# Semaphore signalling and chain count for the third post-norm stage on the Vector engine

A Trainium2 kernel in raw Bass, reviewed for correctness before it was run.

## The reference

~~~python
import numpy as np
import jax
import jax.numpy as jnp
def _softmax(x, axis=-1):
    return jax.nn.softmax(x, axis=axis)
def _gelu(x):
    return jax.nn.gelu(x, approximate=True)
def _silu(x):
    return jax.nn.silu(x)
def _sigmoid(x):
    return jax.nn.sigmoid(x)
def _layernorm(x, axis=-1, eps=1e-05):
    m = jnp.mean(x, axis=axis, keepdims=True)
    v = jnp.var(x, axis=axis, keepdims=True)
    return (x - m) / jnp.sqrt(v + eps)
def _scatter_add(tgt, idx, src, axis=0):
    return tgt.at[idx].add(src)
def _segment_sum(src, seg, n):
    return jax.ops.segment_sum(src, seg, n)
kernel_name = 'mk_seq_postln_d2_jaxref_r8_34032a'
def setup_inputs(seed: int=0):
    np.random.seed(seed)
    _w = jnp.asarray
    def _L0_attn_setup():
        import jax, jax.numpy as jnp
        import numpy as np
        N_HEADS = 16
        key = jax.random.key(seed)
        k1, k2 = jax.random.split(key)
        B, N, D = (2, 256, 128)
        hidden_states = jax.random.normal(k1, (B, N, D), dtype=jnp.float32)
        std = 0.02 / np.sqrt(2.0 * 24 * D)
        queries_weight = jax.random.normal(k2, (D, D), dtype=jnp.float32) * std
        return {'hidden_states': hidden_states, 'queries_weight': queries_weight}
    _L0_attn_in = _L0_attn_setup()
    def _L0_ffn_setup():
        import jax, jax.numpy as jnp
        import numpy as np
        BLOCK = 16
        _GRID = jnp.array([0.0, 0.5, 1.0, 1.5, 2.0, 3.0, 4.0, 6.0], dtype=jnp.float32)
        _MID = jnp.array([0.25, 0.75, 1.25, 1.75, 2.5, 3.5, 5.0], dtype=jnp.float32)
        def fp4_quant_dequant(x):
            shape = x.shape
            xb = x.reshape(shape[:-1] + (shape[-1] // BLOCK, BLOCK))
            scale = jnp.max(jnp.abs(xb), axis=-1, keepdims=True) / 6.0
            scale = jnp.maximum(scale, jnp.float32(1e-12))
            xn = xb / scale
            idx = jnp.searchsorted(_MID, jnp.abs(xn))
            q = _GRID[idx] * jnp.sign(xn) * scale
            return q.reshape(shape)
        def fp4_linear(x, w):
            xq = fp4_quant_dequant(x)
            wq = fp4_quant_dequant(w)
            return jnp.einsum('bsk,nk->bsn', xq, wq)
        key = jax.random.key(seed)
        k1, k2, k3, k4 = jax.random.split(key, 4)
        H, I = (128, 352)
        x = jax.random.normal(k1, (4, 512, H), dtype=jnp.float32)
        w_gate = jax.random.normal(k2, (I, H), dtype=jnp.float32) * 0.02
        w_up = jax.random.normal(k3, (I, H), dtype=jnp.float32) * 0.02
        w_down = jax.random.normal(k4, (H, I), dtype=jnp.float32) * 0.02
        return {'x': x, 'w_gate': w_gate, 'w_up': w_up, 'w_down': w_down}
    _L0_ffn_in = _L0_ffn_setup()
    def _L1_attn_setup():
        import jax, jax.numpy as jnp
        import numpy as np
        B, S, D = (4, 256, 128)
        def _wkv(k, v, time_decay, u):
            w = -jnp.exp(time_decay)
            b, s, d = k.shape
            aa = jnp.zeros((b, d), k.dtype)
            bb = jnp.zeros((b, d), k.dtype)
            pp = jnp.full((b, d), -1e+30, k.dtype)
            def step(carry, kv):
                aa, bb, pp = carry
                kk, vv = kv
                ww = u + kk
                p = jnp.maximum(pp, ww)
                e1 = jnp.exp(pp - p)
                e2 = jnp.exp(ww - p)
                out = (e1 * aa + e2 * vv) / (e1 * bb + e2)
                ww2 = w + pp
                p2 = jnp.maximum(ww2, kk)
                e1b = jnp.exp(ww2 - p2)
                e2b = jnp.exp(kk - p2)
                return ((e1b * aa + e2b * vv, e1b * bb + e2b, p2), out)
            _, outs = jax.lax.scan(step, (aa, bb, pp), (k.transpose(1, 0, 2), v.transpose(1, 0, 2)))
            return outs.transpose(1, 0, 2)
        key = jax.random.key(seed)
        ks = jax.random.split(key, 10)
        s = 0.02
        return {'x': jax.random.normal(ks[0], (B, S, D), jnp.float32), 'time_mix_k': jax.random.uniform(ks[1], (1, 1, D), jnp.float32), 'time_mix_v': jax.random.uniform(ks[2], (1, 1, D), jnp.float32), 'time_mix_r': jax.random.uniform(ks[3], (1, 1, D), jnp.float32), 'time_decay': jax.random.normal(ks[4], (D,), jnp.float32) * 0.1, 'time_first': jax.random.normal(ks[5], (D,), jnp.float32) * 0.1, 'Wk': jax.random.normal(ks[6], (D, D), jnp.float32) * s, 'Wv': jax.random.normal(ks[7], (D, D), jnp.float32) * s, 'Wr': jax.random.normal(ks[8], (D, D), jnp.float32) * s, 'Wo': jax.random.normal(ks[9], (D, D), jnp.float32) * s}
    _L1_attn_in = _L1_attn_setup()
    def _L1_ffn_setup():
        import jax, jax.numpy as jnp
        import numpy as np
        B, S, DIM, FFN, E = (4, 256, 128, 512, 8)
        key = jax.random.key(seed)
        k0, k1, k2, k3 = jax.random.split(key, 4)
        scale = 0.02
        return {'hidden_states': jax.random.normal(k0, (B, S, DIM), jnp.float32), 'router_w': jax.random.normal(k1, (DIM, E), jnp.float32) * scale, 'router_b': jnp.zeros((E,), jnp.float32), 'w1': jax.random.normal(k2, (E, DIM, 2 * FFN), jnp.float32) * scale, 'w2': jax.random.normal(k3, (E, FFN, DIM), jnp.float32) * scale}
    _L1_ffn_in = _L1_ffn_setup()
    _d = {'L0_attn_hidden_states': _L0_attn_in['hidden_states'], 'L0_attn_queries_weight': _L0_attn_in['queries_weight'], 'L0_ffn_w_gate': _L0_ffn_in['w_gate'], 'L0_ffn_w_up': _L0_ffn_in['w_up'], 'L0_ffn_w_down': _L0_ffn_in['w_down'], 'L1_attn_time_mix_k': _L1_attn_in['time_mix_k'], 'L1_attn_time_mix_v': _L1_attn_in['time_mix_v'], 'L1_attn_time_mix_r': _L1_attn_in['time_mix_r'], 'L1_attn_time_decay': _L1_attn_in['time_decay'], 'L1_attn_time_first': _L1_attn_in['time_first'], 'L1_attn_Wk': _L1_attn_in['Wk'], 'L1_attn_Wv': _L1_attn_in['Wv'], 'L1_attn_Wr': _L1_attn_in['Wr'], 'L1_attn_Wo': _L1_attn_in['Wo'], 'L1_ffn_router_w': _L1_ffn_in['router_w'], 'L1_ffn_router_b': _L1_ffn_in['router_b'], 'L1_ffn_w1': _L1_ffn_in['w1'], 'L1_ffn_w2': _L1_ffn_in['w2']}
    _x0 = _d['L0_attn_hidden_states']
    _d['L0_attn_hidden_states'] = jax.random.normal(jax.random.fold_in(jax.random.key(seed), 1), (1, 2048, 128), dtype=_x0.dtype)
    del _x0
    return _d
def reference(L0_attn_hidden_states, L0_attn_queries_weight, L0_ffn_w_gate, L0_ffn_w_up, L0_ffn_w_down, L1_attn_time_mix_k, L1_attn_time_mix_v, L1_attn_time_mix_r, L1_attn_time_decay, L1_attn_time_first, L1_attn_Wk, L1_attn_Wv, L1_attn_Wr, L1_attn_Wo, L1_ffn_router_w, L1_ffn_router_b, L1_ffn_w1, L1_ffn_w2):
    def _L0_attn_ref(hidden_states, queries_weight):
        import jax, jax.numpy as jnp
        import numpy as np
        N_HEADS = 16
        B, N, D = hidden_states.shape
        H = N_HEADS
        hd = D // H
        q = (hidden_states @ queries_weight).reshape(B, N, H, hd).transpose(0, 2, 1, 3)
        xh = hidden_states.reshape(B, N, H, hd)
        k = xh.transpose(0, 2, 3, 1)
        v = xh.transpose(0, 2, 1, 3)
        pre_attn = jnp.tril(jnp.einsum('bhnd,bhdm->bhnm', q, k))
        attn = jnp.einsum('bhnm,bhmd->bhnd', pre_attn, v)
        return attn.transpose(0, 2, 1, 3).reshape(B, N, D)
    def _L0_ffn_ref(x, w_gate, w_up, w_down):
        import jax, jax.numpy as jnp
        import numpy as np
        BLOCK = 16
        _GRID = jnp.array([0.0, 0.5, 1.0, 1.5, 2.0, 3.0, 4.0, 6.0], dtype=jnp.float32)
        _MID = jnp.array([0.25, 0.75, 1.25, 1.75, 2.5, 3.5, 5.0], dtype=jnp.float32)
        def fp4_quant_dequant(x):
            shape = x.shape
            xb = x.reshape(shape[:-1] + (shape[-1] // BLOCK, BLOCK))
            scale = jnp.max(jnp.abs(xb), axis=-1, keepdims=True) / 6.0
            scale = jnp.maximum(scale, jnp.float32(1e-12))
            xn = xb / scale
            idx = jnp.searchsorted(_MID, jnp.abs(xn))
            q = _GRID[idx] * jnp.sign(xn) * scale
            return q.reshape(shape)
        def fp4_linear(x, w):
            xq = fp4_quant_dequant(x)
            wq = fp4_quant_dequant(w)
            return jnp.einsum('bsk,nk->bsn', xq, wq)
        gate = fp4_linear(x, w_gate)
        y = fp4_linear(x, w_up)
        h = jax.nn.silu(gate) * y
        return fp4_linear(h, w_down)
    def _L1_attn_ref(x, time_mix_k, time_mix_v, time_mix_r, time_decay, time_first, Wk, Wv, Wr, Wo):
        import jax, jax.numpy as jnp
        import numpy as np
        B, S, D = (4, 256, 128)
        def _wkv(k, v, time_decay, u):
            w = -jnp.exp(time_decay)
            b, s, d = k.shape
            aa = jnp.zeros((b, d), k.dtype)
            bb = jnp.zeros((b, d), k.dtype)
            pp = jnp.full((b, d), -1e+30, k.dtype)
            def step(carry, kv):
                aa, bb, pp = carry
                kk, vv = kv
                ww = u + kk
                p = jnp.maximum(pp, ww)
                e1 = jnp.exp(pp - p)
                e2 = jnp.exp(ww - p)
                out = (e1 * aa + e2 * vv) / (e1 * bb + e2)
                ww2 = w + pp
                p2 = jnp.maximum(ww2, kk)
                e1b = jnp.exp(ww2 - p2)
                e2b = jnp.exp(kk - p2)
                return ((e1b * aa + e2b * vv, e1b * bb + e2b, p2), out)
            _, outs = jax.lax.scan(step, (aa, bb, pp), (k.transpose(1, 0, 2), v.transpose(1, 0, 2)))
            return outs.transpose(1, 0, 2)
        shifted = jnp.concatenate([jnp.zeros_like(x[:, :1, :]), x[:, :-1, :]], axis=1)
        xk = x * time_mix_k + shifted * (1.0 - time_mix_k)
        xv = x * time_mix_v + shifted * (1.0 - time_mix_v)
        xr = x * time_mix_r + shifted * (1.0 - time_mix_r)
        k = jnp.einsum('bsd,ed->bse', xk, Wk)
        v = jnp.einsum('bsd,ed->bse', xv, Wv)
        r = jax.nn.sigmoid(jnp.einsum('bsd,ed->bse', xr, Wr))
        wkv = _wkv(k, v, time_decay, time_first)
        out = jnp.einsum('bsd,ed->bse', r * wkv, Wo)
        return out
    def _L1_ffn_ref(hidden_states, router_w, router_b, w1, w2):
        import jax, jax.numpy as jnp
        import numpy as np
        B, S, DIM, FFN, E = (4, 256, 128, 512, 8)
        b, s, d = hidden_states.shape
        x = hidden_states.reshape(-1, d)
        logits = x @ router_w + router_b
        route = jax.nn.softmax(logits, axis=1)
        max_prob = jnp.max(route, axis=1, keepdims=True)
        max_ind = jnp.argmax(route, axis=1)
        out = jnp.zeros_like(x)
        num_experts = w1.shape[0]
        for e in range(num_experts):
            h = x @ w1[e]
            a, g = jnp.split(h, 2, axis=1)
            y = jax.nn.silu(a) * g @ w2[e]
            out = jnp.where((max_ind == e)[:, None], y, out)
        out = out * max_prob
        return out.reshape(b, s, d)
    x = L0_attn_hidden_states
    x = _layernorm(x + _L0_attn_ref(x, L0_attn_queries_weight), axis=-1)
    x = _layernorm(x + _L0_ffn_ref(x, L0_ffn_w_gate, L0_ffn_w_up, L0_ffn_w_down), axis=-1)
    x = _layernorm(x + _L1_attn_ref(x, L1_attn_time_mix_k, L1_attn_time_mix_v, L1_attn_time_mix_r, L1_attn_time_decay, L1_attn_time_first, L1_attn_Wk, L1_attn_Wv, L1_attn_Wr, L1_attn_Wo), axis=-1)
    x = _layernorm(x + _L1_ffn_ref(x, L1_ffn_router_w, L1_ffn_router_b, L1_ffn_w1, L1_ffn_w2), axis=-1)
    return x
_drawn_inputs = setup_inputs
def setup_inputs(seed=0):
    import zlib
    import numpy as np
    out = dict(_drawn_inputs(seed))
    spreads = {'L1_ffn_router_b': (0.0, 0.8)}
    factors = {'L0_ffn_w_gate': 5.26,
     'L0_ffn_w_up': 4.805,
     'L0_ffn_w_down': 4.792,
     'L1_attn_time_mix_k': 8.0,
     'L1_attn_time_mix_v': 8.0,
     'L1_attn_time_mix_r': 8.0,
     'L1_attn_time_decay': 8.0,
     'L1_attn_time_first': 8.0,
     'L1_attn_Wk': 8.0,
     'L1_attn_Wv': 4.113,
     'L1_attn_Wr': 8.0,
     'L1_attn_Wo': 4.205,
     'L1_ffn_router_w': 8.0,
     'L1_ffn_w1': 8.0,
     'L1_ffn_w2': 8.0}
    for name, (base, spread) in spreads.items():
        noise = np.random.default_rng([zlib.crc32(name.encode()), seed]).standard_normal(out[name].shape)
        drawn = base * np.exp(spread * noise) if base else spread * noise
        out[name] = jnp.asarray(drawn.astype(out[name].dtype))
    for name, factor in factors.items():
        out[name] = (out[name] * factor).astype(out[name].dtype)
    return out
~~~

## The kernel before

This version deadlocked:

~~~text
DeadlockException: Deadlock detected!
simulate(): machine quiescent with 43 timeline(s) still parked — deadlock:
  core 0 I-1906: parked on SemWait { wait: SyncWait { sync_type: semaphore, id: 174, ant_name: Some("r_mm"), wait_mode: sem_ge_imm, wait_value: Some(2), wait_reg: None }, receive_overhead_ns: 4 }
  core 0 I-2632: parked on SemWait { wait: SyncWait { sync_type: semaphore, id: 135, ant_name: Some("sum_mm"), wait_mode: sem_ge_imm, wait_value: Some(4), wait_reg: None }, receive_overhead_ns: 11 }
  core 0 I-325: parked on SemWait { wait: SyncWait { sync_type: semaphore, id: 137, ant_name: Some("mv_a"), wait_mode: sem_ge_reg, wait_value: None, wait_reg: Some("Pool_tmp_301") }, receive_overhead_ns: 35 }
  core 0 I-327: parked on DeviceAcquire { device: Engine { engine: Pool, component: WAIT_STAGE }, role: OTHER, parts: DeviceParts { mask: 65535, mode: 0 } }
  core 0 I-329: parked on DeviceAcquire { device: Engine { engine: Pool, component: WAIT_STAGE }, role: OTHER, parts: DeviceParts { mask: 65535, mode: 0 } }
  core 0 I-331: parked on DeviceAcquire { device: Engine { engine: Pool, component: WAIT_STAGE }, role: OTHER, parts: DeviceParts { mask: 65535, mode: 0 } }
  core 0 I-829: parked on DeviceAcquire { device: Engine { engine: PE, component: WAIT_STAGE }, role: OTHER, parts: DeviceParts { mask: 65535, mode: 0 } }
[cut]
~~~

Parts that the change does not touch are left out, as marked.

~~~python
from contextlib import ExitStack
import concourse.bass as bass
from concourse import mybir
F32 = mybir.dt.float32
BF16 = mybir.dt.bfloat16
U32 = mybir.dt.uint32
I32 = mybir.dt.int32
ALU = mybir.AluOpType
ACT = mybir.ActivationFunctionType
AX = mybir.AxisListType
P = 128
D = 128
HEADS, HD = 16, 8
SUB = 2
TT = SUB * P
I_FF = 352
QB = 16
F_CHUNKS = [(0, 128), (128, 128), (256, 96)]
E_N, FFN = 8, 512
FC = FFN // P
EPS = 1e-5
HALF_BITS = 0.5
EXP_MASK = 0x7F800000
ROUND_MAGIC = 1.5 * 2.0 ** 22
TIES_DOWN = 1.0 - 2.0 ** -22
ROW = D + 4
COL_PROB, COL_TOKEN = D, D + 1
class Chain:
    def __init__(self, eng, sem, per_tile):
        self.eng, self.sem, self.per_tile, self.n, self.last = eng, sem, per_tile, 0, None
# ... lines 31 to 44 left out
def mk_seq(nc, a):
    x_in, out = a["hidden_states"], a["out"]
    N = x_in.shape[0]
    TILES = N // TT
    COLS = N // P
    BLOCKS = COLS + E_N - 1
    SLOTS = BLOCKS * P
    with ExitStack() as ctx:
        def sb(name, shape, dt=F32):
            return ctx.enter_context(nc.sbuf_tensor(name, shape, dt))
        def sem(name):
            return ctx.enter_context(nc.semaphore(name))
        bank = [ctx.enter_context(nc.psum_tensor(f"bank{i}", [P, 512], F32)) for i in range(8)]
        TZ_LO, TZ_HI, BANK_A, BANK_END, BANK_GATE, BANK_UP, BANK_IN, BANK_MID = bank
# ... lines 59 to 70 left out
        NWB = (6 * D + I_FF) // QB
# ... lines 72 to 93 left out
        HALF = HD // 2
# ... lines 95 to 120 left out
        rb = sb("rb", [P, SUB, D])
        x2 = [sb(f"x2_{i}", [P, SUB, D]) for i in range(2)]
        x2T = [sb(f"x2T_{i}", [D, TT + 1]) for i in range(2)]
        ppkv = [sb(f"ppkv_{i}", [D, 3, TT + 1]) for i in range(2)]
# ... lines 125 to 175 left out
        slots_dram = nc.dram_tensor("slots_dram", [SLOTS, ROW], F32).ap()
        S = {n: sem(n) for n in (
# ... lines 178 to 183 left out
            "rb_ready", "mv_b", "rs_b", "x2_ready",
            "c1_act", "c2_dve", "c2_pool", "c2_act", "x2T_mm", "x2T_ready", "kv_mm", "kv_ready", "r_mm", "tr_ready", "pp_ready",
            "arg_out_ready", "arg_st_ready", "e_ready", "in_ready", "frac_ready", "wkv_ready", "y_ready", "o_mm",
            "rc_ready", "mv_c", "rs_c", "x3_ready", "x3T_mm", "x3T_ready", "lg_mm", "lg_done",
            "x3_kept0", "x3_kept1",
            "r_dve", "r_act", "r_top", "r_exp", "r_onehot", "rank_mm", "slots_made", "rows_made", "dispatched",
# ... lines 190 to 206 left out
        LAG = {"A1": 0, "A2": 1, "B1": 1, "B2": 2, "C1": 2, "C2": 3}
        ROUNDS = TILES + max(LAG.values())
# ... lines 209 to 292 left out
        def _(gp):
# ... lines 294 to 312 left out
            gp.wait_ge(S["consts"], 4)
            a1_chain = Chain(gp, S["a1_pool"], 3)
            a2_chain = Chain(gp, S["a2_pool"], 1)
            b1_chain = Chain(gp, S["b1_pool"], 2)
            b2_chain = Chain(gp, S["b2_pool"], 2)
            c2_chain = Chain(gp, S["c2_pool"], 2)
            chains = {"A1": a1_chain, "A2": a2_chain, "B1": b1_chain, "B2": b2_chain, "C2": c2_chain}
            def rstd(chain, k):
                chain.did(gp.tensor_tensor(ve[k][:, :], mv[k][:, :, 1], eps2[:, :], ALU.add))
                chain.after()
                chain.did(gp.tensor_tensor(rs[k][:, :], ve[k][:, :], minus_half[:, :], ALU.pow), S["rs_" + k])
# ... lines 324 to 345 left out
            def b_round_x(t, par):
                gp.wait_ge(S["qx"], t + 1)
                b1_chain.did(gp.tensor_tensor(qw1[:, :], qv1[:, :], qm1[:, :], ALU.add))
                b1_chain.after()
                b1_chain.did(gp.tensor_tensor(qw1[:, :], qw1[:, :], qm1[:, :], ALU.subtract))
# ... lines 351 to 394 left out
            ], lambda part, t: chains[part].tile(t) if part in chains else None)
# ... lines 396 to 409 left out
            def inverse(b, par):
                gp.wait_ge(S["mv_d"], b + 1)
                gp.tensor_tensor(ve["d"][:, par:par + 1], mv["d"][:, par, 1:2], eps2[:, 0:1], ALU.add).then_inc(S["d_pool"], 1)
                gp.wait_ge(S["d_pool"], b + 1)
                gp.tensor_tensor(rs["d"][:, par:par + 1], ve["d"][:, par:par + 1], minus_half[:, 0:1], ALU.pow).then_inc(S["rs_d"], 1)
# ... lines 415 to 429 left out
        def _(pe):
# ... lines 431 to 459 left out
            def a_sum(s):
                def step(t, par):
                    pe.wait_ge(prod_ready[s], t + 1)
                    if s == 0:
                        pe.wait_ge(S["mask_ready"], t + 1)
                        tiles_done(pe, S["rc_ready"], t - 3)
                    o = BANK_END[:, s * P:(s + 1) * P]
                    for i in range(HD):
# ... lines 468 to 499 left out
            def b_down(t, par):
                pe.wait_ge(hT_ready[1], t + 1)
                tiles_done(pe, S["ra_ready"], t + 1)
                tiles_done(pe, S["rc_ready"], t - 2)
                for s in range(SUB):
                    for c, (f0, fn) in enumerate(F_CHUNKS):
# ... lines 506 to 508 left out
            def c_transpose(t, par):
                pe.wait_ge(S["x2_ready"], t + 1)
                tiles_done(pe, S["xqT_ready"], t + 1)
                for s in range(SUB):
                    mm = pe.transpose(BANK_IN[:, s * P:(s + 1) * P], x2[par][:, s, :], ident[:, :])
                mm.then_inc(S["x2T_mm"], 1)
            def mix(o, w, par):
# ... lines 516 to 567 left out
            H_BANKS = [(bank[0], bank[1]), (bank[3], bank[4])]
            BANK_XT, BANK_HT, BANK_Y = bank[5], bank[6], bank[7]
# ... lines 570 to 611 left out
        def _(act):
            a2_chain = Chain(act, S["a2_act"], 4)
            b2_chain = Chain(act, S["b2_act"], 6)
            c1_chain = Chain(act, S["c1_act"], 1)
            c2_chain = Chain(act, S["c2_act"], 7)
            chains = {"A2": a2_chain, "B2": b2_chain, "C1": c1_chain, "C2": c2_chain}
            def normalise(chain, k, t, src, dst, done):
                act.wait_ge(S["mv_" + k], t + 1)
                chain.did(act.activation(neg_mean[k][:, :], mv[k][:, :, 0], ACT.Copy, scale=-1.0))
                act.wait_ge(S["rs_" + k], t + 1)
                chain.after()
                for s in range(SUB):
                    chain.did(act.activation(shift[k][:, s:s + 1], neg_mean[k][:, s:s + 1], ACT.Identity, scale=rs[k][:, s:s + 1]))
                chain.after()
                for s in range(SUB):
                    chain.did(act.activation(dst[:, s, :], src[:, s, :], ACT.Identity, scale=rs[k][:, s:s + 1],
                                             bias=shift[k][:, s:s + 1]), None if s == 0 else done)
            def a_xT(t, par):
                act.wait_ge(S["xT_mm"], t + 1)
                tiles_done(act, S["qq_mm"], t - 1)
                act.activation(xT[:, :], BANK_A[:, 0:TT], ACT.Copy).then_inc(S["xT_ready"], 1)
            def a_qq(t, par):
                act.wait_ge(S["qq_mm"], t + 1)
                tiles_done(act, S["sum_mm"], t - 1)
                act.activation(qq[:, :], BANK_A[:, :], ACT.Copy).then_inc(S["qq_ready"], 1)
            def a_out(t, par):
                tiles_done(act, S["rb_ready"], t - 2)
                normalise(a2_chain, "a", t, ra, x1[par], S["x1_ready"])
            def b_xqT(t, par):
                act.wait_ge(S["xqT_mm"], t + 1)
                tiles_done(act, gu_mm[1], t - 1)
                act.activation(xqT[:, :], BANK_IN[:, 0:TT], ACT.Copy).then_inc(S["xqT_ready"], 1)
            def b_tanh(s):
                def step(t, par):
                    act.wait_ge(gu_mm[s], t + 1)
                    tiles_done(act, h_ready[s], t - 1)
                    act.activation(th[:, s, :], BANK_GATE[:, 0:I_FF], ACT.Tanh, scale=0.5).then_inc(th_ready[s], 1)
                return step
            def b_hT(s):
                def step(t, par):
                    act.wait_ge(hT_mm[s], t + 1)
                    tiles_done(act, S["down_mm"], t - 1)
                    b2_chain.did(act.activation(hT[:, s, 0:2, :].rearrange("p c n -> p (c n)"), BANK_MID[:, 0:2 * P], ACT.Copy))
                    b2_chain.did(act.activation(hT[0:96, s, 2, :], BANK_MID[0:96, 2 * P:3 * P], ACT.Copy), hT_ready[s])
                return step
            def b_out(t, par):
                tiles_done(act, S["rc_ready"], t - 2)
                normalise(b2_chain, "b", t, rb, x2[par], S["x2_ready"])
            def c_x2T(t, par):
                act.wait_ge(S["x2T_mm"], t + 1)
                c1_chain.did(act.activation(x2T[par][:, 0:1], x2T[1 - par][:, TT:TT + 1], ACT.Copy))
                c1_chain.did(act.activation(x2T[par][:, 1:TT + 1], BANK_IN[:, 0:TT], ACT.Copy), S["x2T_ready"])
            def c_kv(t, par):
                act.wait_ge(S["kv_mm"], t + 1)
                tiles_done(act, S["in_ready"], t - 2)
                c1_chain.did(act.activation(ppkv[par][:, 1:3, 0:TT], BANK_IN[:, :].rearrange("p (w n) -> p w n", w=2),
                                            ACT.Copy), S["kv_ready"])
            def c_r(t, par):
                act.wait_ge(S["r_mm"], t + 1)
                tiles_done(act, S["y_ready"], t - 1)
                c1_chain.did(act.activation(tr[:, :], BANK_IN[:, 0:TT], ACT.Tanh, scale=0.5), S["tr_ready"])
            def c_exp(t, par):
                act.wait_ge(S["arg_out_ready"], t + 1)
                act.wait_ge(S["arg_st_ready"], t + 1)
                c2_chain.did(act.activation(e_out[:, :], arg_out[:, 0, :], ACT.Exp))
                c2_chain.did(act.activation(in_out[:, 1, :], arg_out[:, 1, :], ACT.Exp, bias=first[:, :]))
                c2_chain.did(act.activation(e_st[:, :], arg_st[:, 0, :], ACT.Exp, bias=w_decay[:, :]))
                c2_chain.did(act.activation(in_st[:, 1, :], arg_st[:, 1, :], ACT.Exp), S["e_ready"])
            def c_out(t, par):
                act.wait_ge(x3_kept[par], t * 8 + 8 * (2 - par))
                normalise(c2_chain, "c", t, rc, x3[par], S["x3_ready"])
            def c_x3T(t, par):
                act.wait_ge(S["x3T_mm"], t + 1)
                c2_chain.did(act.activation(x3T[:, :], BANK_MID[:, 0:TT], ACT.Copy), S["x3T_ready"])
            def c_lg(t, par):
                act.wait_ge(S["lg_mm"], t + 1)
                c2_chain.did(act.activation(logits[:, bass.ds(t * SUB, SUB), :].rearrange("p c e -> p (c e)"),
                                            BANK_MID[:, 0:SUB * E_N], ACT.Copy), S["lg_done"])
            def prepare_weights():
                act.wait_ge(S["w_loaded"], 16 * N_W_LOADS)
                act.activation(decay_exp[:, :], decay[:, :], ACT.Exp).then_inc(S["decay_made"], 1)
                act.activation(wo_half[:, :], wo[:, :], ACT.Copy, scale=0.5).then_inc(S["w_folded"], 1)
                act.wait_ge(S["decay_made"], 1)
                act.activation(w_decay[:, :], decay_exp[:, :], ACT.Copy, scale=-1.0).then_inc(S["decay_made"], 1)
                act.wait_ge(S["mixes_made"], 1)
                for w in range(3):
                    act.activation(w_cur[:, w, :], w_kvr[:, w, :], ACT.Identity, scale=mixes[:, w:w + 1]).then_inc(S["w_folded"], 1)
                    act.activation(w_prev[:, w, :], w_kvr[:, w, :], ACT.Identity, scale=anti_mixes[:, w:w + 1]).then_inc(S["w_folded"], 1)
                act.wait_ge(S["w_transposed"], 1)
                for g in range(2):
                    act.activation(w_gu[:, g, :], [BANK_GATE, BANK_UP][g][:, 0:I_FF], ACT.Copy).then_inc(S["w_ready"], 1)
                act.activation(w_dn[:, 0:2, :].rearrange("p c n -> p (c n)"), BANK_MID[:, 0:2 * P], ACT.Copy, scale=0.5).then_inc(S["w_ready"], 1)
                act.activation(w_dn[0:96, 2, :], BANK_MID[0:96, 2 * P:3 * P], ACT.Copy, scale=0.5).then_inc(S["w_ready"], 1)
            pipeline(act, [
                ("A1", a_xT), ("B2", b_hT(0)), ("A2", a_out), ("B2", b_hT(1)), ("C2", c_exp), ("A1", a_qq),
                ("B1", b_xqT), ("B1", b_tanh(0)), ("B2", b_out), ("C1", c_x2T), ("B1", b_tanh(1)),
                ("C1", c_kv), ("C2", c_out), ("C1", c_r), ("C2", c_x3T), ("C2", c_lg),
            ], lambda part, t: chains[part].tile(t) if part in chains else None, after_first=prepare_weights)
            act.wait_ge(S["r_top"], 1)
            act.activation(el[:, :, :], eq[:, :, :], ACT.Exp).then_inc(S["r_exp"], 1)
            H_BANKS = [(bank[0], bank[1]), (bank[3], bank[4])]
            def up(b, par):
                act.wait_ge(S["xbT_mm"], b + 1)
                if not (isinstance(b, int) and b < 2):
                    act.wait_ge(S["h_mm"], b - 1)
                act.activation(xbT[par][:, :], bank[5][:, 0:P], ACT.Copy).then_inc(S["xbT_ready"], 1)
                act.wait_ge(S["h_mm"], b + 1)
                if not (isinstance(b, int) and b < 2):
                    act.wait_ge(S["hh_ready"], b - 1)
                act.activation(tha[par][:, :], H_BANKS[par][0][:, :], ACT.Tanh, scale=0.5).then_inc(S["tha_ready"], 1)
            def down(b):
                act.wait_ge(S["hhT_mm"], b + 1)
                if not (isinstance(b, int) and b < 1):
                    act.wait_ge(S["y_mm"], b)
                act.activation(hhT[:, :, :].rearrange("p c n -> p (c n)"), bank[6][:, :], ACT.Copy).then_inc(S["hhT_ready"], 1)
            up(0, 0)
            up(1, 1)
            down(0)
            up(2, 0)
            down(1)
            with act.Fori(0, (BLOCKS - 3) // 4) as i:
                b4 = i * 4 + 3
                for k in range(4):
                    up(b4 + k, (3 + k) % 2)
                    down(b4 + (k - 1))
            down(BLOCKS - 1)
        @block.vector
        def _(ve_):
            v = ve_
            a1_chain = Chain(v, S["a1_dve"], 9)
            b1_chain = Chain(v, S["b1_dve"], 13)
            b2_chain = Chain(v, S["b2_dve"], 4)
            c2_chain = Chain(v, S["c2_dve"], 12)
            chains = {"A1": a1_chain, "B1": b1_chain, "B2": b2_chain, "C2": c2_chain}
            def quantise(chain, src, n, sc, vv, mm, floor, last_sem=None):
                nb = n // QB
                chain.did(v.tensor_reduce(sc[:, 0, :], src.rearrange("p (b e) -> p b e", e=QB), AX.X, ALU.max,
                                          apply_absolute_value=True))
                chain.after()
                chain.did(v.tensor_scalar(sc[:, 1, :], sc[:, 0, :], 1.0 / 6.0, floor, ALU.mult, ALU.max))
                chain.after()
                chain.did(v.reciprocal(sc[:, 2, :], sc[:, 1, :]))
                chain.after()
                chain.did(v.scalar_tensor_tensor(
                    out=vv.rearrange("p (b e) -> p b e", e=QB), in0=src.rearrange("p (b e) -> p b e", e=QB),
                    scalar=TIES_DOWN, in1=sc[:, 2, :].unsqueeze(2).broadcast_to([P, nb, QB]), op0=ALU.mult, op1=ALU.mult))
                chain.after()
                chain.did(v.tensor_scalar(mm.bitcast(U32), vv.bitcast(U32), EXP_MASK, None, ALU.bitwise_and))
                chain.after()
                chain.did(v.tensor_scalar(mm, mm, 1.0, ROUND_MAGIC, ALU.max, ALU.mult), last_sem)
            def norm_stats(chain, k, src):
                for s in range(SUB):
                    chain.did(v.bn_stats(stats[k][:, s, :], src[:, s, :]))
                chain.after()
                chain.did(v.memset(carrier[:, :], 0.0))
                for s in range(SUB):
                    chain.did(v.bn_aggr(mv[k][:, s, :], stats[k][:, s, :]), None if s == 0 else S["mv_" + k])
            def a_state(t, par):
                v.wait_ge(S["xT_ready"], t + 1)
                tiles_done(v, S["mask_ready"], t - 1)
                a1_chain.did(v.tensor_tensor(state_mid[:, :], state[par][:, :], BANK_A[:, TT:TT + P], ALU.add))
                a1_chain.after()
                a1_chain.did(v.tensor_tensor(state[1 - par][:, :], state_mid[:, :], BANK_A[:, TT + P:TT + 2 * P], ALU.add), S["st_ready"])
            def a_prod(s):
                def step(t, par):
                    if s == 0:
                        v.wait_ge(S["qq_ready"], t + 1)
                    v.wait_ge(tz_mm[s], t + 1)
                    tiles_done(v, S["sum_mm"] if s else S["sum0_mm"], t - 1)
                    q = qq[:, s * P:(s + 1) * P].rearrange("p (h i) -> p i h", i=HD)
                    to = prod[s][:, :, :].rearrange("p i (h j) -> p i h j", j=HD)
                    top = TZ_LO[:, :].rearrange("p (i h j) -> p i h j", i=HALF, j=HD)
                    low = TZ_HI[:, 0:HALF * HEADS * HALF].rearrange("p (i h j) -> p i h j", i=HALF, j=HALF)
                    def scaled(i0, j0, nj, sums_ij):
                        return v.tensor_tensor(to[:, i0:i0 + HALF, :, j0:j0 + nj], sums_ij,
                                               q[:, i0:i0 + HALF, :].unsqueeze(3).broadcast_to([P, HALF, HEADS, nj]), ALU.mult)
                    a1_chain.did(scaled(0, 0, HD, top))
                    a1_chain.did(scaled(HALF, 0, HALF, top[:, :, :, HALF:HD].rearrange("p j h i -> p i h j")))
                    a1_chain.did(scaled(HALF, HALF, HALF, low), prod_ready[s])
                return step
            def a_norm(t, par):
                v.wait_ge(S["sum_mm"], t + 1)
                tiles_done(v, S["x1_ready"], t - 1)
                a1_chain.did(v.tensor_tensor(ra[:, :, :], BANK_END[:, 0:TT].rearrange("p (s d) -> p s d", s=SUB),
                                             xa[par][:, :, :], ALU.add), S["ra_ready"])
                a1_chain.after()
                norm_stats(a1_chain, "a", ra)
            def b_quant_x(t, par):
                v.wait_ge(S["x1_ready"], t + 1)
                tiles_done(v, S["xq_ready"], t - 1)
                quantise(b1_chain, x1[par][:, :, :].rearrange("p s d -> p (s d)"), TT, sc1, qv1[:, :], qm1[:, :], 1e-12, S["qx"])
            def b_gate(s):
                def step(t, par):
                    v.wait_ge(th_ready[s], t + 1)
                    b1_chain.did(v.scalar_tensor_tensor(out=ug[:, s, :], in0=th[:, s, :], scalar=1.0,
                                                       in1=BANK_GATE[:, 0:I_FF], op0=ALU.add, op1=ALU.mult))
                    b1_chain.after()
                    b1_chain.did(v.tensor_tensor(h2[:, s, :], ug[:, s, :], BANK_UP[:, 0:I_FF], ALU.mult), h_ready[s])
                return step
            def b_quant_h(t, par):
                b1_chain.after()
                tiles_done(v, S["hq_ready"], t - 1)
                quantise(b1_chain, h2[:, :, :].rearrange("p s f -> p (s f)"), SUB * I_FF, sc2, qv2[:, :], qm2[:, :], 2e-12)
                b1_chain.after()
                b1_chain.did(v.tensor_tensor(qw2[:, :], qv2[:, :], qm2[:, :], ALU.add), S["qh"])
            def b_norm(t, par):
                v.wait_ge(S["down_mm"], t + 1)
                tiles_done(v, S["x2_ready"], t - 1)
                b2_chain.did(v.tensor_tensor(rb[:, :, :], BANK_END[:, 0:TT].rearrange("p (s d) -> p s d", s=SUB),
                                            x1[par][:, :, :], ALU.add), S["rb_ready"])
                b2_chain.after()
                norm_stats(b2_chain, "b", rb)
            def c_peaks(t, par):
                v.wait_ge(S["kv_ready"], t + 1)
                cur, old = ppkv[par], ppkv[1 - par]
                c2_chain.did(v.tensor_copy(cur[:, 0, 0:1], old[:, 0, TT:TT + 1]))
                c2_chain.did(v.tensor_copy(sums[par][:, :, 0:1], sums[1 - par][:, :, TT:TT + 1]))
                c2_chain.after()
                c2_chain.did(v.tensor_tensor_scan(cur[:, 0, 1:TT + 1], w_decay_row[:, :], cur[:, 1, 0:TT], cur[:, 0, 0:1],
                                                 ALU.add, ALU.max), S["pp_ready"])
                c2_chain.after()
                c2_chain.did(v.scalar_tensor_tensor(out=peak[:, :], in0=cur[:, 1, 0:TT], scalar=first[:, 0:1],
                                                   in1=cur[:, 0, 0:TT], op0=ALU.add, op1=ALU.max))
                c2_chain.after()
                c2_chain.did(v.tensor_tensor(arg_out[:, :, :], cur[:, 0:2, 0:TT],
                                            peak[:, :].unsqueeze(1).broadcast_to([D, 2, TT]), ALU.subtract), S["arg_out_ready"])
            def c_sums(t, par):
                v.wait_ge(S["in_ready"], t + 1)
                for w in range(2):
                    c2_chain.did(v.tensor_tensor_scan(sums[par][:, w, 1:TT + 1], e_st[:, :], in_st[:, w, :],
                                                     sums[par][:, w, 0:1], ALU.mult, ALU.add))
                c2_chain.after()
                c2_chain.did(v.tensor_tensor(frac[:, :, :], sums[par][:, :, 0:TT],
                                            e_out[:, :].unsqueeze(1).broadcast_to([D, 2, TT]), ALU.mult))
                c2_chain.after()
                c2_chain.did(v.tensor_tensor(frac[:, :, :], frac[:, :, :], in_out[:, :, :], ALU.add))
                c2_chain.after()
                c2_chain.did(v.reciprocal(rden[:, :], frac[:, 1, :]), S["frac_ready"])
            def c_y(t, par):
                v.wait_ge(S["wkv_ready"], t + 1)
                v.wait_ge(S["tr_ready"], t + 1)
                c2_chain.did(v.scalar_tensor_tensor(out=yT[:, :], in0=tr[:, :], scalar=1.0, in1=wkv[:, :],
                                                   op0=ALU.add, op1=ALU.mult), S["y_ready"])
            def c_norm(t, par):
                v.wait_ge(S["o_mm"], t + 1)
                tiles_done(v, S["x3_ready"], t - 1)
                c2_chain.did(v.tensor_tensor(rc[:, :, :], BANK_END[:, 0:TT].rearrange("p (s d) -> p s d", s=SUB),
                                            x2[par][:, :, :], ALU.add))
                c2_chain.after()
                norm_stats(c2_chain, "c", rc)
            v.memset(state[0][:, :], 0.0).then_inc(S["w_padded"], 1)
            v.memset(w_raw[96:128, 2 * D:3 * D], 0.0).then_inc(S["w_padded"], 1)
            v.memset(w_raw[96:128, 5 * D:6 * D], 0.0).then_inc(S["w_padded"], 1)
            v.memset(w_decay_row[:, :], 0.0).then_inc(S["w_padded"], 1)
            v.memset(ones_bf[:, :], 1.0).then_inc(S["w_padded"], 1)
            v.memset(x2T[1][:, TT:TT + 1], 0.0).then_inc(S["w_padded"], 1)
            v.memset(ppkv[1][:, 0, TT:TT + 1], -1e30).then_inc(S["w_padded"], 1)
            v.memset(sums[1][:, :, TT:TT + 1], 0.0).then_inc(S["w_padded"], 1)
            v.memset(zero8[:, :], 0.0).then_inc(S["w_padded"], 1)
            v.wait_ge(S["w_padded"], 9)
            def quantise_weights():
                v.wait_ge(S["w_ffn_loaded"], 16 * N_FFN_LOADS)
                w_chain = Chain(v, S["w_quant_chain"], 9)
                w_chain.tile(0)
                quantise(w_chain, w_raw[:, :], 6 * D + I_FF, w_sc, w_v[:, :], w_m[:, :], 1e-12)
                w_chain.after()
                w_chain.did(v.tensor_tensor(w_v[:, :], w_v[:, :], w_m[:, :], ALU.add))
                w_chain.after()
                w_chain.did(v.tensor_tensor(w_v[:, :], w_v[:, :], w_m[:, :], ALU.subtract))
                w_chain.after()
                w_chain.did(v.tensor_tensor(
                    w_raw[:, :].rearrange("p (b e) -> p b e", e=QB), w_v[:, :].rearrange("p (b e) -> p b e", e=QB),
                    w_sc[:, 1, :].unsqueeze(2).broadcast_to([P, NWB, QB]), ALU.mult), S["w_quantised"])
                v.wait_ge(S["w_loaded"], 16 * N_W_LOADS)
                v.tensor_scalar(anti_mixes[:, :], mixes[:, :], -1.0, 1.0, ALU.mult, ALU.add).then_inc(S["mixes_made"], 1)
                v.wait_ge(S["decay_made"], 2)
                v.tensor_scalar(w_decay_row[:, :], w_decay_row[:, :], w_decay[:, 0:1], None, ALU.add).then_inc(S["w_padded"], 1)
                v.wait_ge(S["w_padded"], 10)
            pipeline(v, [
                ("C2", c_peaks), ("A1", a_state), ("B1", b_quant_x), ("B2", b_norm), ("A1", a_prod(0)),
                ("C2", c_sums), ("B1", b_gate(0)), ("C2", c_y), ("A1", a_prod(1)), ("C2", c_norm),
                ("B1", b_gate(1)), ("B1", b_quant_h), ("A1", a_norm),
            ], lambda part, t: chains[part].tile(t) if part in chains else None, after_first=quantise_weights)
            r = Chain(v, S["r_dve"], 17)
            r.tile(0)
            CE = [P, COLS, E_N]
            v.wait_ge(S["lg_done"], TILES)
            for e in range(E_N):
                r.did(v.memset(desc[:, e:e + 1], float(E_N - e))) if e == 0 else v.memset(desc[:, e:e + 1], float(E_N - e)).then_inc(S["w_padded"], 1)
            r.did(v.tensor_tensor(lb[:, :, :], logits[:, :, :], router_b[:, :].unsqueeze(1).broadcast_to(CE), ALU.add))
            r.after()
            v.wait_ge(S["w_padded"], 10 + E_N - 1)
            r.did(v.tensor_reduce(top[:, :], lb[:, :, :], AX.X, ALU.max))
            r.after()
            r.did(v.tensor_tensor(eq[:, :, :], lb[:, :, :], top[:, :].unsqueeze(2).broadcast_to(CE), ALU.subtract), S["r_top"])
            r.did(v.tensor_tensor(onehot[:, :, :], lb[:, :, :], top[:, :].unsqueeze(2).broadcast_to(CE), ALU.is_equal))
            r.after()
            r.did(v.tensor_tensor(lb[:, :, :], onehot[:, :, :], desc[:, :].unsqueeze(1).broadcast_to(CE), ALU.mult))
            r.after()
            r.did(v.tensor_reduce(first_of[:, :], lb[:, :, :], AX.X, ALU.max))
            r.after()
            r.did(v.tensor_tensor(onehot[:, :, :], lb[:, :, :], first_of[:, :].unsqueeze(2).broadcast_to(CE), ALU.is_equal))
            r.after()
            v.tensor_copy(onehot_bf[:, :, :], onehot[:, :, :]).then_inc(S["r_onehot"], 1)
            r.did(v.tensor_reduce(count[:, :], onehot[:, :, :].rearrange("p c e -> p e c"), AX.X, ALU.add))
            r.after()
            v.tensor_copy(count_bf[:, :], count[:, :]).then_inc(S["r_onehot"], 1)
            v.wait_ge(S["r_exp"], 1)
            r.did(v.tensor_reduce(sume[:, :], el[:, :, :], AX.X, ALU.add))
            r.after()
            r.did(v.reciprocal(sume[:, :], sume[:, :]))
            r.after()
            v.tensor_scalar(rows[:, :, COL_PROB], sume[:, :], 0.5, None, ALU.mult).then_inc(S["rows_made"], 1)
            v.wait_ge(S["rank_mm"], 1)
            BIG = 1.5 * 2.0 ** 23
            r.did(v.tensor_scalar(nblk[:, :], BANK_END[:, 0:E_N], 1.0 / P, (P - 1.0) / P - 0.5 + 0.5 / P, ALU.mult, ALU.add))
            r.after()
            r.did(v.tensor_scalar(nblk[:, :], nblk[:, :], BIG, BIG, ALU.add, ALU.subtract))
            r.after()
            r.did(v.tensor_tensor_scan(blk_end[:, :], nblk[:, :], zero8[:, :], 0.0, ALU.add, ALU.add))
            r.after()
            r.did(v.tensor_tensor(blk_off[:, :], blk_end[:, :], nblk[:, :], ALU.subtract))
            r.after()
            r.did(v.tensor_scalar(blk_off[:, :], blk_off[:, :], float(P), None, ALU.mult))
            r.after()
            r.did(v.tensor_tensor(slot3[:, :, :], BANK_A[:, 0:COLS * E_N].rearrange("p (c e) -> p c e", e=E_N),
                                  blk_off[:, :].unsqueeze(1).broadcast_to(CE), ALU.add))
            r.after()
            r.did(v.tensor_tensor(slot3[:, :, :], slot3[:, :, :], onehot[:, :, :], ALU.mult))
            r.after()
            v.tensor_reduce(slot_f[:, :], slot3[:, :, :], AX.X, ALU.add).then_inc(S["d_dve"], 1)
            v.wait_ge(S["rows_made"], 4)
            v.tensor_tensor(blk_cmp[:, :, :], blk_iota[:, :].unsqueeze(2).broadcast_to([1, BLOCKS, E_N]),
                            blk_end[0:1, :].unsqueeze(1).broadcast_to([1, BLOCKS, E_N]), ALU.is_ge).then_inc(S["d_dve"], 1)
            v.wait_ge(S["d_dve"], 2)
            v.tensor_copy(slot_u[:, :], slot_f[:, :]).then_inc(S["d_dve"], 1)
            v.tensor_reduce(blk_e[:, :], blk_cmp[:, :, :], AX.X, ALU.add).then_inc(S["d_dve"], 1)
            v.wait_ge(S["d_dve"], 4)
            v.tensor_scalar(blk_ei[:, :], blk_e[:, :], float(E_N - 1), None, ALU.min).then_inc(S["slots_made"], 1)
            H_BANKS = [(bank[0], bank[1]), (bank[3], bank[4])]
            DB, DN = 4, 3
            def gate(b, par, earlier=True):
                v.wait_ge(S["tha_ready"], b + 1)
                v.scalar_tensor_tensor(out=ag[par][:, :], in0=tha[par][:, :], scalar=1.0, in1=H_BANKS[par][0][:, :],
                                       op0=ALU.add, op1=ALU.mult).then_inc(S["d_dve"], 1)
                if earlier:
                    finish_out(b - 2, par)
                v.wait_ge(S["d_dve"], b * DN + (DB + 1 - (0 if isinstance(b, int) and b == 0 else 2)))
                if earlier:
                    v.wait_ge(S["hhT_mm"], b - 1)
                v.tensor_tensor(hh[par][:, :], ag[par][:, :], H_BANKS[par][1][:, :], ALU.mult).then_inc(S["hh_ready"], 1)
            def finish_stats(b, ring, last=0):
                par = ring % 2
                v.wait_ge(S["y_mm"], b + 1)
                if not (isinstance(b, int) and b < 2):
                    v.wait_ge(S["yb_ready"], b - 1)
                v.scalar_tensor_tensor(out=rd[par][:, :], in0=bank[7][:, 0:D], scalar=xb[ring][:, COL_PROB:COL_PROB + 1],
                                       in1=xb[ring][:, 0:D], op0=ALU.mult, op1=ALU.add).then_inc(S["d_dve"], 1)
                if not (isinstance(b, int) and b < 2):
                    v.wait_ge(stored[par], (b - par) * 8)
                v.tensor_copy(tok_u[par][:, :], xb[ring][:, COL_TOKEN:COL_TOKEN + 1]).then_inc(S["rd_ready"], 1)
                n_dve = b * DN + (DB + 3 - last)
                v.wait_ge(S["d_dve"], n_dve)
                v.bn_stats(stats["d"][:, par, :], rd[par][:, :]).then_inc(S["d_dve"], 1)
                v.wait_ge(S["d_dve"], n_dve + 1)
                v.memset(carrier[:, :], 0.0).then_inc(S["d_carrier"], 1)
                v.bn_aggr(mv["d"][:, par, :], stats["d"][:, par, :]).then_inc(S["mv_d"], 1)
            def finish_out(b, par):
                v.wait_ge(S["rs_d"], b + 1)
                v.tensor_scalar(yb[par][:, :], rd[par][:, :], mv["d"][:, par, 0:1], rs["d"][:, par:par + 1], ALU.subtract,
                                ALU.mult).then_inc(S["yb_ready"], 1)
            gate(0, 0, earlier=False)
            gate(1, 1, earlier=False)
            finish_stats(0, 0)
            gate(2, 0)
            finish_stats(1, 1)
            with v.Fori(0, (BLOCKS - 3) // 4) as i:
                b4 = i * 4 + 3
# ... lines 990 to 995 left out
N_FFN_LOADS, N_W_LOADS = 5, 9
def kernel(**inputs):
# ... lines 998 to 1015 left out
    for name, array in laid.items():
        arrays["in_" + name] = np.ascontiguousarray(array)
        handles[name] = nc.dram_tensor("in_" + name, arrays["in_" + name].shape, F32, kind="ExternalInput").ap()
    out_shape = laid["hidden_states"].shape
    handles["out"] = nc.dram_tensor("out_dram", out_shape, F32, kind="ExternalOutput").ap()
# ... lines 1021 to 1024 left out
~~~

## The change

The Vector engine's `c_norm` step adds the time-mix output held in `BANK_END` to `x2` and then computes the statistics for the layer norm. The revision makes that residual add increment `rc_ready`. TensorE then knows that `BANK_END` may be written again, and ScalarE knows that the `x2` buffer may be refilled. Because the add now signals `rc_ready` in place of the stage's private chain semaphore, the chain's increments per tile go from 12 to 11.

~~~diff
--- before.py
+++ after.py
@@ -740,9 +740,9 @@
             v = ve_
             a1_chain = Chain(v, S["a1_dve"], 9)
             b1_chain = Chain(v, S["b1_dve"], 13)
             b2_chain = Chain(v, S["b2_dve"], 4)
-            c2_chain = Chain(v, S["c2_dve"], 12)
+            c2_chain = Chain(v, S["c2_dve"], 11)
             chains = {"A1": a1_chain, "B1": b1_chain, "B2": b2_chain, "C2": c2_chain}
             def quantise(chain, src, n, sc, vv, mm, floor, last_sem=None):
                 nb = n // QB
                 chain.did(v.tensor_reduce(sc[:, 0, :], src.rearrange("p (b e) -> p b e", e=QB), AX.X, ALU.max,
@@ -855,9 +855,9 @@
             def c_norm(t, par):
                 v.wait_ge(S["o_mm"], t + 1)
                 tiles_done(v, S["x3_ready"], t - 1)
                 c2_chain.did(v.tensor_tensor(rc[:, :, :], BANK_END[:, 0:TT].rearrange("p (s d) -> p s d", s=SUB),
-                                            x2[par][:, :, :], ALU.add))
+                                            x2[par][:, :, :], ALU.add), S["rc_ready"])
                 c2_chain.after()
                 norm_stats(c2_chain, "c", rc)
             v.memset(state[0][:, :], 0.0).then_inc(S["w_padded"], 1)
             v.memset(w_raw[96:128, 2 * D:3 * D], 0.0).then_inc(S["w_padded"], 1)
~~~

## The check

The check is the build for the chip, then a run in the instruction-level simulator with its race detector on. The run must end, and the outputs must be finite and agree with the reference within bounds. The ways it can end:

A. it passes
B. a data race: two accesses to the same memory (SBUF, PSUM or DRAM) that nothing orders, a PSUM bank conflict among them
C. a semaphore race: a wait that different increments can meet, or an increment or clear that is not ordered with a wait and can change what the wait sees
D. deadlock or hang: instructions wait on each other for ever, whether the build finds the cycle, the simulator stops, or the run times out
E. NaN or inf turns up in an output or on the way
F. wrong values: finite, but they differ from the reference by more than the check allows
G. a read of memory that was never written or still holds another tile's data, or an access out of bounds
H. the build refuses the kernel: no space, an operand or instruction that the hardware rules do not allow, or a check of the builder such as low-precision accumulation
I. the chip stops the program with an error

## The review, before the run

**What the earlier deadlock says.** The visible code has three waits on `rc_ready`: `a_sum` (`t - 3`), `b_down` (`t - 2`) and `b_out` (`t - 2`). No visible line of the earlier version increments it. `tiles_done(eng, sem, n)` must mean "tile n is done", so sem >= n+1. `a_xT` waits for `qq_mm` of tile `t - 1` before it overwrites `xT`, which fits only that reading.

By that reading `a_sum(0)` at t=3 needs `rc_ready >= 1`. The listed waiters agree: Vector at `sum_mm >= 4` (`a_norm`, tile 3) and ScalarE at `r_mm >= 2` (`c_r`, tile 1), both in round 3. ScalarE's `c_out(0)` comes before that `c_r` in the same round. So `o_mm`, `c_norm(0)` and `mv_c` had already happened, and TensorE issues the o matmul before `a_sum(0)`. The new increment therefore sits upstream of the wait.

**Chain count.** `did(inst, done)` must replace the chain increment by `done`. A1 has 14 calls, 5 of them with a `done`, and its constant is 9. B1 gives 5+2+6 = 13, and B2 gives 4.
- C2 on Vector, `c_peaks`: two copies and one `scalar_tensor_tensor`, 3.
- `c_sums`: two scans and two `frac` ops, 4.
- `c_y`: 0.
- `c_norm`: the add is now 0; `norm_stats` gives two `bn_stats`, the memset and the first `bn_aggr`, 4.

The total is 11, matching `Chain(v, S["c2_dve"], 11)`. A stale 12 would not have matched; that is closed.

**`after()` behind a signalled op.** `did(..., S["rc_ready"])` followed by `c2_chain.after()` has the shape of `a_norm` with `ra_ready` and `b_norm` with `rb_ready`. Both already ran in rounds 0 to 3. `rc_ready` rises once per tile from one in-order engine, so no other increment can meet a wait.

**`BANK_END`.** Vector reads it in the order `b_norm`, `c_norm`, `a_norm`.
- `a_sum(0)` in round r waits for rc of tile r-3, which is this round's `c_norm`. `a_sum(1)` follows it in TensorE order.
- `b_down` waits for ra of tile r-1 and rc of tile r-4, both from the previous round.
- The o matmul follows `y_ready`, which Vector raises after `b_norm`.
- In the drain rounds `a_sum` is gone, but `b_down` still waits on rc. In round 10 the o matmul depends on `c_y(7)`, which follows `c_norm(6)` on Vector.

The add signals at completion, so its PSUM read is finished before TensorE writes the bank.

**`x2` and `rc`.** `b_out(t)` refills `x2[par]` after rc of tile t-2, its last Vector reader. `rc` is rewritten only after `tiles_done(v, S["x3_ready"], t - 1)`.

**Cycles in later rounds.** In round 4, `b_down(2)` and `b_out(2)` need `rc_ready >= 1`, which round 3 supplies. `c_y` needs `tr_ready` from the previous round's `c_r`. `c_kv` needs `in_ready` of tile r-4. No wait points forward.

**Other state in the stage.** `arg_out` is overwritten after `kv_ready(t)`, and ScalarE raises that after `c_exp(t-1)`. `ppkv` is guarded by `in_ready` and by ScalarE order. The carries `ppkv[1]`, `sums[1]` and `x2T[1]` are initialised.

**Tail, newly reached.** The router chain counts 17. `w_padded` reaches 10+7 = 17. `d_dve` runs 5, 6, 7/8, 9, 10/11, 12, matching the `gate` and `finish_stats` formulas. With 23 blocks, (23-3)/4 = 5 exact trips. The block-count rounding is right at counts 0, 1 and 128.

**Numerics.** The change only moves a signal. The half factors for tanh-based silu and sigmoid, the 2e-12 floor and the -1e30 start match the reference.

**Least trusted.** The elided TensorE C steps, the dispatch code and the tail of the Vector loop matter most. The earlier run never reached the tail, so a second fault could sit there. A hidden second increment of `rc_ready`, or a hidden wait on `c2_dve` using 12, would also hurt, but nothing visible suggests either.

Chances: A 0.73, B 0.07, C 0.03, D 0.07, E 0.01, F 0.05, G 0.02, H 0.01, I 0.01.

Forecast: A

## The result

The version passed the check.

## Why

The earlier run and the change together decide the main point. Before, `S["rc_ready"]` was waited on but no printed line raised it, and the run deadlocked. After, `c_norm`'s add carries `S["rc_ready"]`, the count is `Chain(v, S["c2_dve"], 11)`, and the run passes. Nothing else differs.

**Where the earlier run stopped.** By `LAG`, round 3 is A1 tile 3, C1 tile 1 and C2 tile 0.
- ScalarE lists `("C2", c_out)` before `("C1", c_r)`. Its listed wait, `r_mm` at 2, is `c_r` of tile 1 under `act.wait_ge(S["r_mm"], t + 1)`. So `c_out` of tile 0 had passed its `mv_c` wait, and `c_norm` of tile 0 had run.
- Vector lists `c_norm` before `a_norm`. Its listed wait, `sum_mm` at 4, is `a_norm` of tile 3.
- TensorE's `a_sum(0)` at tile 3 asks `tiles_done(pe, S["rc_ready"], t - 3)`, its first real demand, for tile 0. It must run before `sum_mm` can reach 4.

So TensorE waited for a signal that no engine raised, and Vector, ScalarE and Pool waited behind it. The listing shows TensorE only queued, and part of it is cut, so this holder is inferred from the code.

**Why the new signal closes no cycle.** The add waits for `o_mm` and for `x3_ready` of the previous tile. In the earlier run `c_norm` of tile 0 had already run while `a_sum(0)` of tile 3 had not finished. For that first demand the increment therefore lies upstream of the wait; for later tiles the pass shows that no cycle forms.

**The chain count.** A `did` call with a second semaphore does not raise the chain. The other chains confirm it: A1 has 14 calls, 5 with a signal, and is declared 9. C2 on Vector now has 3 plain calls in `c_peaks`, 4 in `c_sums`, none in `c_y`, and 4 from `norm_stats`: 11. Left at 12, the declared total would not match, since only 11 arrive per tile (not run). With 11 but no signal on the add, the calls that raise the chain would be 12 per tile, which does not match either (not run).

**`BANK_END`.** In the tile rounds three matmul steps write it and Vector reads it in the order `b_norm`, `c_norm`, `a_norm`. `a_sum(0)` in round r waits for `rc_ready` of tile r - 3, this round's `c_norm`. `b_down` waits for `ra_ready` of tile r - 1 and `rc_ready` of tile r - 4. The signal is on the instruction that reads the bank. On an earlier instruction it could let TensorE overwrite the bank during the read (not run).

**`x2` and `rc`.** `b_out` refills `x2[par]` after `tiles_done(act, S["rc_ready"], t - 2)`, whose tile has the same parity. `rc` is rewritten after `tiles_done(v, S["x3_ready"], t - 1)`.

**The tail.** The passing run also executes the router and the 23-block expert loop, which the deadlocked run never reached. The numbers fit: 17 on `w_padded`, 4 on `d_dve` before the first `gate`, and (23 - 3)/4 = 5 trips.

**Not settled.** The bodies of `did`, `after`, `tile` and `tiles_done`, TensorE's step order and the o matmul are left out. So no printed line shows how `after()` behind the add covers `rc`, now that the add no longer raises the chain; `a_norm` and `b_norm` have the same shape. At the last tile, `b_down` asks `tiles_done(pe, S["ra_ready"], t + 1)`, which is tile 8 of tiles 0 to 7. The pass implies that a left-out line limits this, but no printed line shows it.

## On a chip

The check covers the build and a simulator run; nothing shown ran on a chip. The Trainium skill's page "VectorE: DVE Perf Modes" reports a trn2 bug in which high-rate semaphore increments from one engine can deadlock another, and advises spacing dense on-completion increments from several engines; this kernel's code puts an increment on almost every printed Vector, ScalarE and Pool instruction. Activation-table error that could flip a rounding or routing decision is also left open.

## The review in hindsight

The forecast was right. Two steps decided it: "No visible line of the earlier version increments it", which tied the deadlock to a missing producer, and the C2 count, "The total is 11, matching `Chain(v, S["c2_dve"], 11)`". Fixing the counting rule from A1, B1 and B2 first made that count firm. Using the earlier listing to show that `c_norm` of tile 0 had already run closed the question of a new cycle at the first demand.

One real gap: the review wrote "No wait points forward" and discussed the drain rounds without taking the waits at t + 1 to the last tile. For t = 7, `tiles_done(pe, S["ra_ready"], t + 1)` and `tiles_done(pe, S["xqT_ready"], t + 1)` name tile 8, which does not exist, since 2048 / 256 gives 8 tiles. With the review's own reading of the helper this would demand a ninth increment and hang unless the index is limited. The helper's body is left out, so the limit could not be read, but the suspicion belonged in the review as an open one.

## What to carry to other kernels

When a semaphore has waits, find the line that raises it and count its increments per trip; a name in the semaphore list and several waiters prove nothing about a producer. When an instruction's increment is moved from a private running count to another semaphore, recount every call of that stage and compare with the declared total, using the untouched stages to learn the counting rule, and check that the waits behind that instruction on its own engine still cover it. Take each wait with an index offset to the first and the last trip, and look for the line that limits it.
